# A change to a kernel

A Trainium2 kernel in raw Bass. Each change is traced through the code before it is run; then its result is given, and at the end why.

## The inputs

From the reference program:

~~~python
kernel_name = 'mk_decoder_postln_d1_seqx_r2_0a5fe8'
~~~

The reference program's inputs, by name, type and shape:

~~~text
x: float32 [16, 256, 512]
ctx_1024: float32 [16, 256, 512]
L0_attn_norm_w: float32 [512]
L0_attn_in_proj_w: float32 [2320, 512]
L0_attn_conv_w: float32 [1280, 4]
L0_attn_conv_b: float32 [1280]
L0_attn_dt_bias: float32 [16]
L0_attn_A_log: float32 [16]
L0_attn_D: float32 [16]
L0_attn_ssm_norm_w: float32 [1024]
L0_attn_out_proj_w: float32 [512, 1024]
L0_attn_post_norm_w: float32 [512]
L0_attn_gate_w: float32 [1376, 512]
L0_attn_up_w: float32 [1376, 512]
L0_attn_down_w: float32 [512, 1376]
L0_xattn_Wq: float32 [512, 512]
L0_xattn_bq: float32 [512]
L0_xattn_Wk: float32 [512, 512]
L0_xattn_bk: float32 [512]
L0_xattn_Wv: float32 [512, 512]
L0_xattn_bv: float32 [512]
L0_xattn_Wo: float32 [512, 512]
L0_xattn_bo: float32 [512]
L0_ffn_w1: float32 [2048, 512]
L0_ffn_b1: float32 [2048]
L0_ffn_w2: float32 [512, 2048]
L0_ffn_b2: float32 [512]
~~~

## The kernel

This version passes the check below. Parts that the changes do not touch are left out, as marked.

~~~python
import concourse.bass as bass
from concourse import mybir
from contextlib import ExitStack
F32 = mybir.dt.float32
F32R = mybir.dt.float32r
F16 = mybir.dt.float16
F8 = mybir.dt.float8e4
ALU = mybir.AluOpType
ACT = mybir.ActivationFunctionType
AX = mybir.AxisListType
P = 128
BATCH, SEQ, DM = 16, 256, 512
TOK = BATCH * SEQ
NT = 512
NP = TOK // NT
TT = NT // P
KD = DM // P
# ... lines 18 to 23 left out
RMS_EPS, LN_EPS = 1e-6, 1e-5
# ... lines 25 to 28 left out
HG = DM // P
HF = 4 * DM
KF = HF // P
# ... lines 32 to 41 left out
def step_0(i):
    return isinstance(i, int) and i == 0
def final(i):
    return isinstance(i, int) and i == NP - 1
def steps(eng, main):
    main(0)
    with eng.Fori(1, NP - 1) as i:
        main(i)
    main(NP - 1)
# ... lines 51 to 85 left out
class Shared:
    def __init__(self, nc, sem):
        sb = Place(nc, "sh")
        sb.start(ROOM)
        self.xf = sb("xf", [P, TT, DM])
        self.u_hi, self.u_lo = sb("u_hi", [P, KD, NT], F32R), sb("u_lo", [P, KD, NT], F32R)
        self.ident = sb("ident", [P, P])
        self.rms_eps, self.ln_eps, self.mhalf = sb("rms_eps", [P, TT]), sb("ln_eps", [P, TT]), sb("mhalf", [P, TT])
# ... lines 94 to 96 left out
        self.junk = sb("junk", [P, DM], mybir.dt.bfloat16)
# ... lines 98 to 103 left out
class Weights:
# ... lines 105 to 108 left out
        last = {}
# ... lines 110 to 163 left out
    def by_pool(self, pool, upto):
        G = self.nc.gpsimd
        for p in self.pieces[self.pool_next:upto]:
            pool.wait_ge(*p["hi_at"])
            G.tensor_tensor(p["lo"], p["staged"], p["hi"].bitcast(F32), ALU.subtract).then_inc(self.su.pool_lo, 1)
# ... lines 169 to 172 left out
AT_COLS = (("bq", HG), ("bk", HG), ("bv", DM), ("bo", DM), ("qscale", 1))
QM_COLS = (("b1", KF), ("b2", DM))
# ... lines 175 to 184 left out
def stage_mixer(nc, sem, su, sh, ps, x, h1, inp):
# ... lines 186 to 188 left out
    sb = Place(nc, "mx")
# ... lines 190 to 194 left out
    wout_hi, wout_lo = sb("wout_hi", [P, KI, DM], F32R), sb("wout_lo", [P, KI, DM], F32R)
# ... lines 196 to 206 left out
    xr = sb("xr", [P, TT, DM])
# ... lines 208 to 223 left out
    stats, mv = sb("stats", [P, 2, 6]), sb("mv", [P, 2, 2])
# ... lines 225 to 230 left out
    xf, u_hi, u_lo, ident, eps, mhalf, junk, ms, rs0, rs = (
        sh.xf, sh.u_hi, sh.u_lo, sh.ident, sh.rms_eps, sh.mhalf, sh.junk, sh.ms, sh.rs0, sh.rs)
    Y, BC, MISC = ps[4], ps[5:7], ps[7]
    CB = [ps[5], ps[6]] + [ps[n % 4] for n in range(2, NCONV)]
    def win(o, e):
        if o < DI:
            return wz_hi, wz_lo, slice(o, e)
        return wx_hi, wx_lo, slice(o - DI, e - DI)
# ... lines 239 to 253 left out
    names = ("bn x0 xr st dtp dtc dtt in G dat bc zp xt y out ss a nab ee u ln c rec c2 sp dt dta da dah dal "
# ... lines 255 to 258 left out
    def ahead(i):
        return isinstance(i, int) and i == NP - 1
# ... lines 261 to 264 left out
    def x_bank(c):
        return ps[2 + c] if c < 2 else MISC
    def sync(sp):
        xs, hs = tokens(x), tokens(h1)
        def main(i):
# ... lines 270 to 275 left out
            if final(i):
                sp.wait_ge(s["sl"], NCONV * NP)
                sp.wait_ge(s["G"], NP)
# ... lines 279 to 291 left out
    def scalar(act):
        A = nc.scalar.activation
        d = {k: v[:, :, :] for k, v in dts.items()}
        def square(i, t):
# ... lines 296 to 298 left out
            A(junk[:, :], xf[:, t, :], ACT.Square, scale=DM ** -0.5, accum_out=ms[:, t:t + 1]).then_inc(s["sq"], 1)
        def norm(i, t):
            act.wait_ge(s["r"], i + 1)
            A(xf[:, t, :], xf[:, t, :], ACT.Copy, scale=rs[:, t:t + 1]).then_inc(s["un"], 1)
# ... lines 303 to 308 left out
        def first(i):
            for t, waste in ((1, junk[:, :]), (2, zs[0][:, :])):
                act.wait_ge(*((s["x0"], 16) if t == 1 else (s["xf"], 16)))
                A(waste, xf[:, t, :], ACT.Square, scale=DM ** -0.5, accum_out=ms[:, t:t + 1]).then_inc(s["sq"], 1)
            norm(i, 0)
# ... lines 314 to 326 left out
        def silu(i, n):
            c = CH[n]
            act.wait_ge(s["cv"], 3 * NCONV * i + 3 * (n + 1))
            if n == 0:
                at(act, s["G"], i)
# ... lines 332 to 337 left out
        def zsilu(i, c):
# ... lines 339 to 341 left out
            A(zs[c % 2][:, :], MISC[:, :], ACT.Silu).then_inc(s["z"], 1)
        def take_dt(i):
            act.wait_ge(s["dtp"], i + 1)
            A(cT[:, :], MISC[:, :], ACT.Copy).then_inc(s["dtc"], 1)
# ... lines 346 to 356 left out
        def main(i):
# ... lines 358 to 372 left out
            for n in range(2, NCONV - 1):
                if n == NCONV - 4:
                    act.wait_ge(s["G"], i + 1)
                    at(act, s["M"], 2 * NH * i)
                    A(g0[:, :], MISC[:, :], ACT.Copy).then_inc(s["Ge"], 1)
# ... lines 378 to 387 left out
            for j in range(KI):
# ... lines 389 to 395 left out
                if j in (5, 6):
                    norm(i + 1, 2 * j - 10)
                    norm(i + 1, 2 * j - 9)
# ... lines 399 to 422 left out
    def gpsimd(pool):
        G = nc.gpsimd.tensor_tensor
        def first(i):
            at(pool, s["un"], TT * i)
            pool.wait_ge(s["sq"], TT * i + TT - 2)
            G(rs0[:, :], ms[:, :], eps[:, :], ALU.add).then_inc(s["r0"], 1)
            pool.wait_ge(s["r0"], i + 1)
            G(rs[:, :], rs0[:, :], mhalf[:, :], ALU.pow).then_inc(s["r"], 1)
        def add_squares(i, j):
            pool.wait_ge(s["gs"], 2 * KI * i + 2 * j + 2)
            at(pool, s["acc"], 7 * i + j - 1)
            G(acc[:, :], acc[:, :], sq[:, :], ALU.add).then_inc(s["acc"], 1)
        def main(i):
# ... lines 436 to 439 left out
            for h in range(NH):
                pool.wait_ge(s["sc"], NH * i + h + 1)
                G(m0[h % 4][:, :], m0[h % 4][:, :], g0[:, :], ALU.mult).then_inc(s["M"], 1)
                G(m1[h % 4][:, :], m1[h % 4][:, :], g1[:, :], ALU.mult).then_inc(s["M"], 1)
# ... lines 444 to 452 left out
            G(rg[:, :], v0[:, :], mhalf[:, :], ALU.pow).then_inc(s["rg"], 1)
            if not final(i):
                pool.wait_ge(s["xr"], 16 * i + 16)
            for n, t in () if final(i) else enumerate(OUT):
                pool.wait_ge(s["ho"], TT * i + n + 1)
                G(xr[:, t, :], xr[:, t, :], m0[t][:, :], ALU.add).then_inc(s["h1"], 1)
        pool.wait_ge(su.dve, dve_0 + 4)
        pool.wait_ge(s["r0"], 1)
        G(rs[:, :], rs0[:, :], mhalf[:, :], ALU.pow).then_inc(s["r"], 1)
        steps(pool, main)
    def vector(dve):
        V = nc.vector
# ... lines 465 to 471 left out
        def first(i):
            V.memset(eps[:, :], RMS_EPS).then_inc(su.dve, 1)
            V.memset(mhalf[:, :], -0.5).then_inc(su.dve, 1)
            V.memset(sh.ln_eps[:, :], LN_EPS).then_inc(su.dve, 1)
# ... lines 476 to 478 left out
            for n, t in enumerate((0, TT - 1)):
                dve.wait_ge(*((s["x0"], 16) if t == 0 else (s["xf"], 16)))
                V.bn_stats(stats[:, n, :], xf[:, t, :]).then_inc(s["bn"], 1)
                dve.wait_ge(s["bn"], 3 * n + 1)
                V.bn_aggr(mv[:, n, :], stats[:, n, :]).then_inc(s["bn"], 1)
                dve.wait_ge(s["bn"], 3 * n + 2)
                V.scalar_tensor_tensor(ms[:, t:t + 1], mv[:, n, 0:1], mv[:, n, 0:1], mv[:, n, 1:2], ALU.mult,
                                       ALU.add).then_inc(s["bn"], 1)
            dve.wait_ge(s["sq"], 2)
            dve.wait_ge(s["bn"], 6)
            V.tensor_scalar(rs0[:, :], ms[:, :], RMS_EPS, None, ALU.add).then_inc(s["r0"], 1)
# ... lines 490 to 499 left out
            V.tensor_tensor(w_dt[:, :, :], w_hi[:, :, cut].bitcast(F32), w_lo[:, :, cut].bitcast(F32), ALU.add).then_inc(su.dve, 1)
# ... lines 501 to 506 left out
        def conv(i, n):
# ... lines 508 to 511 left out
            for back in range(1, DCONV):
                if back > 1:
                    dve.wait_ge(s["cv"], 3 * NCONV * i + 3 * n + back - 1)
                V.scalar_tensor_tensor(dst[:, :, back:SEQ], src[:, :, 0:SEQ - back], conv_w[:, c, 3 - back:4 - back],
                                       dst[:, :, back:SEQ], ALU.mult, ALU.add).then_inc(s["cv"], 1)
        def scan(i, h):
# ... lines 518 to 522 left out
            V.tensor_tensor_scan(m0[h % 4][:, :], bank[:, :], eye0[:, :], 0.0, ALU.mult, ALU.add)
            V.tensor_tensor_scan(m1[h % 4][:, 0:P], bank[:, P:SEQ], ident[:, :], 0.0, ALU.mult, ALU.add)
            V.tensor_tensor_scan(m1[h % 4][:, P:2 * P], bank[:, SEQ + P:2 * SEQ], ident[:, :], 0.0, ALU.mult,
                                 ALU.add).then_inc(s["sc"], 1)
# ... lines 527 to 538 left out
        def dt_first(i):
            dve.wait_ge(s["dtt"], i + 1)
            V.tensor_tensor(d["a"], MISC[:, 0:TT * NH].rearrange("p (t h) -> p t h", h=NH), dt_bias[:, :, :],
                            ALU.add).then_inc(s["a"], 1)
            dve.wait_ge(s["a"], i + 1)
            V.scalar_tensor_tensor(d["nab"], d["a"], -1.0, d["a"], ALU.mult, ALU.min).then_inc(s["nab"], 1)
        def dt_second(i):
            dve.wait_ge(s["ee"], i + 1)
            V.tensor_scalar(d["u"], d["ee"], 1.0, None, ALU.add).then_inc(s["u"], 1)
            dve.wait_ge(s["u"], i + 1)
            V.scalar_tensor_tensor(d["c"], d["u"], -1.0, d["ee"], ALU.add, ALU.subtract).then_inc(s["c"], 1)
            V.reciprocal(d["rec"], d["u"]).then_inc(s["rec"], 1)
        def dt_third(i):
# ... lines 552 to 558 left out
            V.scalar_tensor_tensor(d["dt"], d["a"], 0.0, d["sp"], ALU.max, ALU.add).then_inc(s["dt"], 1)
# ... lines 560 to 563 left out
        def main(i):
# ... lines 565 to 599 left out
            for j in range(KI):
# ... lines 601 to 610 left out
                V.scalar_tensor_tensor(xc[:, j, :], xc[:, j, :], d_col[:, j:j + 1], Y[:, :], ALU.mult,
                                       ALU.add).then_inc(s["t"], 1)
# ... lines 613 to 630 left out
            V.tensor_scalar(v0[:, :], Y[:, 0:TT], 1.0 / DI, RMS_EPS, ALU.mult, ALU.add).then_inc(s["sse"], 1)
# ... lines 632 to 637 left out
            for t in range(TT) if final(i) else ():
                V.scalar_tensor_tensor(xr[:, t, :], ps[t][:, :], rg[:, t:t + 1], xr[:, t, :], ALU.mult,
                                       ALU.add).then_inc(s["h1"], 1)
        first(0)
        steps(dve, main)
    def tensor(pe):
        T = nc.tensor
# ... lines 645 to 655 left out
        def first(i):
            pe.wait_ge(su.dve, dve_0 + 6)
            for n in range(IDLE):
                T.matmul(MISC[:, :], daT[:, 0:P], daT[:, :], start=True, stop=True)
# ... lines 660 to 677 left out
        def z_in(i, c):
# ... lines 679 to 686 left out
            project(MISC, E_Z + P * c).then_inc(s["zp"], 1)
# ... lines 688 to 731 left out
        def dt_in(i):
# ... lines 733 to 738 left out
            for u in (u_hi, u_lo):
                for k in range(KD):
                    last = T.matmul(MISC[CW * k:CW * (k + 1), :], w_dt[:, k, :], u[:, k, :].bitcast(F32), start=u is u_hi,
                                    stop=u is u_lo)
            last.then_inc(s["dtp"], 1)
        def turn_dt(i):
            for t in range(TT):
                last = T.matmul(MISC[:, NH * t:NH * t + NH], cT[:, P * t:P * t + P], sel_dt, start=True, stop=True)
            last.then_inc(s["dtt"], 1)
        def main(i):
# ... lines 749 to 766 left out
            for b in range(2):
                o = SEQ * b
                T.matmul(MISC[:, o:o + SEQ], bT[:, o:o + P], cT[:, o:o + SEQ], start=True, stop=True)
                last = T.matmul(BC[1][:, P * b:P * b + P], bT[:, o + P:o + SEQ], cT[:, o + P:o + SEQ], start=True, stop=True)
            last.then_inc(s["G"], 1)
# ... lines 772 to 815 left out
def residual_statistics(nc, dve, s, i, r, stats, mv):
    for t in range(TT):
        dve.wait_ge(s["res"], TT * i + t + 1)
        nc.vector.bn_stats(stats[:, t, :], r[:, t, :]).then_inc(s["bn"], 1)
    for t in range(TT):
        dve.wait_ge(s["res"], TT)
        dve.wait_ge(s["bn"], TT * i + TT)
        nc.vector.bn_aggr(mv[:, t, :], stats[:, t, :]).then_inc(s["mv"], 1)
def residual_norm(nc, dve, s, i, r, stats, mv, rstd, out):
    residual_statistics(nc, dve, s, i, r, stats, mv)
    dve.wait_ge(s["rstd"], i + 1)
    for t in range(TT):
        nc.vector.tensor_scalar(out[:, t, :], r[:, t, :], mv[:, t, 0:1], rstd[:, t:t + 1], ALU.subtract,
                                ALU.mult).then_inc(s["ln"], 1)
def residual_rstd(nc, pool, s, i, mv, var, rstd, eps, mhalf):
    at(pool, s["ln"], TT * i)
    pool.wait_ge(s["mv"], TT * i + TT)
    nc.gpsimd.tensor_tensor(var[:, :], mv[:, :, 1], eps[:, :], ALU.add).then_inc(s["var"], 1)
    pool.wait_ge(s["var"], i + 1)
    nc.gpsimd.tensor_tensor(rstd[:, :], var[:, :], mhalf[:, :], ALU.pow).then_inc(s["rstd"], 1)
def stage_gated_mlp(nc, sem, su, sh, ps, prev, x, h1, x1, inp):
    me = Stage()
    smalls, dve_0 = su.stage(smalls=0, dves=0)
    sb = Place(nc, "gm")
# ... lines 840 to 848 left out
    def down_of(c):
        dn_hi[c], dn_lo[c] = sb(f"dn_hi{c}", [P, DM], F32R), sb(f"dn_lo{c}", [P, DM], F32R)
# ... lines 851 to 860 left out
    r = sb("r", [P, TT, DM])
    sb.start(SEG[5])
    xr = sb("xr", [P, TT, DM])
# ... lines 864 to 870 left out
    stats, mv = sb("stats", [P, TT, 6]), sb("mv", [P, TT, 2])
    var, rstd = sb("var", [P, TT]), sb("rstd", [P, TT])
    hf, u_hi, u_lo, ident, post_w, rms_eps, ln_eps, mhalf, junk, ms, rs0, rs = (
        sh.xf, sh.u_hi, sh.u_lo, sh.ident, sh.post_w, sh.rms_eps, sh.ln_eps, sh.mhalf, sh.junk, sh.ms, sh.rs0, sh.rs)
# ... lines 875 to 893 left out
    B = NP
    names = "hr xr st gt up dn sg m mh ml hx res bn mv var rstd ln".split()
# ... lines 896 to 902 left out
    def norm(dve, i, t):
        dve.wait_ge(s["rstd"], i + 1)
        nc.vector.tensor_scalar(r[:, t, :], r[:, t, :], mv[:, t, 0:1], rstd[:, t:t + 1], ALU.subtract,
                                ALU.mult).then_inc(s["ln"], 1)
    me.store, me.norm = store, norm
    def sync(sp):
        xs, hs, os = tokens(x), tokens(h1), tokens(x1)
        def main(i):
# ... lines 911 to 916 left out
            if final(i):
                me.nxt.load_small(sp)
                sp.wait_ge(s["hx"], TT * NP)
# ... lines 920 to 924 left out
                sp.wait_ge(s["ml"], KM * NP)
# ... lines 926 to 929 left out
        sp.wait_ge(prev.s["st"], 16 * NP)
        sp.wait_ge(*wt.lows())
        steps(sp, main)
    def scalar(act):
        A = nc.scalar.activation
        def stats_norm(i):
            act.wait_ge(s["xf"], 16 * (i + B) + 16)
            for t in range(TT):
                act.wait_ge(s["sq"], TT * (i + B) + t - 2)
                A(junk[:, :], hf[:, t, :], ACT.Square, scale=DM ** -0.5, accum_out=ms[:, t:t + 1]).then_inc(s["sq"], 1)
# ... lines 940 to 957 left out
        def main(i):
# ... lines 959 to 961 left out
            for j in range(KM):
                if step_0(i):
                    if j == 0:
                        act.wait_ge(prev.s["out"], KI * NP)
                    elif j == 2:
                        act.wait_ge(prev.s["st"], 16 * NP)
# ... lines 968 to 991 left out
    def gpsimd(pool):
        G = nc.gpsimd.tensor_tensor
        def first(i):
            pool.wait_ge(s["un"], TT * (i + B))
            pool.wait_ge(s["sq"], TT * (i + B) + TT - 2)
            G(rs0[:, :], ms[:, :], rms_eps[:, :], ALU.add).then_inc(s["r0"], 1)
            pool.wait_ge(s["r0"], i + B + 1)
            G(rs[:, :], rs0[:, :], mhalf[:, :], ALU.pow).then_inc(s["r"], 1)
        def main(i):
            pool.wait_ge(s["xr"], 16 * i + 16)
            pool.wait_ge(s["hr"], 16 * i + 16)
            for t in range(TT):
                G(r[:, t, :], r[:, t, :], xr[:, t, :], ALU.add).then_inc(s["hx"], 1)
# ... lines 1005 to 1009 left out
            residual_rstd(nc, pool, s, i, mv, var, rstd, ln_eps, mhalf)
        steps(pool, main)
    def vector(dve):
        V = nc.vector
# ... lines 1014 to 1028 left out
        def main(i):
            if step_0(i):
                wt.low(dve, split_by(0))
            for j in range(KM):
                product(i, j)
                if j == 0 and not step_0(i):
                    for t in range(TT):
                        me.norm(dve, i - 1, t)
                if step_0(i):
                    if j == 2:
                        dve.wait_ge(prev.s["st"], 16 * NP)
# ... lines 1040 to 1055 left out
            for t in range(TT):
                V.tensor_tensor(r[:, t, :], ps[t][:, :], r[:, t, :], ALU.add).then_inc(s["res"], 1)
            residual_statistics(nc, dve, s, i, r, stats, mv)
        steps(dve, main)
    def tensor(pe):
        T = nc.tensor
        def turn(i, k):
            if k == 0:
                if isinstance(i, int) and i == NP:
# ... lines 1065 to 1074 left out
        def project(bank, way, j, n):
            hi, lo, cut = gu_hi[j // 4], gu_lo[j // 4], slice(P * (j % 4), P * (j % 4) + n)
# ... lines 1077 to 1080 left out
        def gate_up(i, j):
# ... lines 1082 to 1084 left out
            if step_0(i) and j == 1:
                pe.wait_ge(prev.s["sse"], NP)
# ... lines 1087 to 1090 left out
        def down(i, j):
            n = rows(j)
            if j == 0 and step_0(i):
                pe.wait_ge(prev.s["h1"], TT * NP)
            elif j == 0:
                pe.wait_ge(s["res"], TT * i)
# ... lines 1097 to 1118 left out
def stage_attention(nc, sem, su, sh, ps, prev, x1, x2, inp):
# ... lines 1120 to 1123 left out
    sb = Place(nc, "at")
    w = {}
    def weight_of(n):
        w[n] = (sb(f"{n}_hi", [P, KD, DM], F32R), sb(f"{n}_lo", [P, KD, DM], F32R))
# ... lines 1128 to 1148 left out
    v = sb("v", [P, TT, DM])
# ... lines 1150 to 1153 left out
    r = sb("r", [P, TT, DM])
# ... lines 1155 to 1159 left out
    stats, mv = sb("stats", [P, TT, 6]), sb("mv", [P, TT, 2])
    var, rstd = sb("var", [P, TT]), sb("rstd", [P, TT])
    part = columns(cols, AT_COLS)
    bq, bk, bv, bo, qscale = (part[n] for n in ("bq", "bk", "bv", "bo", "qscale"))
    xf, u_hi, u_lo, ident, eps, mhalf = sh.xf, sh.u_hi, sh.u_lo, sh.ident, sh.ln_eps, sh.mhalf
    SC, PT, O, AB = ps[0:4], ps[4], ps[5], ps[6:8]
    B = 2 * NP
    pieces = []
    def weight(n, g):
        if n in ("wq", "wk"):
            e = slice(P * g, P * g + P)
# ... lines 1171 to 1179 left out
    names = ("cf xr st chi clo proj phi pout S nm e pt pte pv ou rinv rhi rlo rt rte rb on "
             "ohi olo hx res bn mv var rstd ln").split()
# ... lines 1182 to 1220 left out
    def before(i, slot, more=True):
# ... lines 1222 to 1258 left out
        V = nc.vector
# ... lines 1260 to 1264 left out
    me.projected = before(NP - 1, AHEAD) + TT
    me.load_small, me.load_context, me.constants = load_small, load_context, constants
    me.context_high, me.context_low = context_high, context_low
    def sync(sp):
# ... lines 1269 to 1272 left out
        def main(i):
            sp.wait_ge(prev.s["st"], 16 * NP - 16 if step_0(i) else 16 * NP)
# ... lines 1275 to 1279 left out
            if final(i):
                sp.wait_ge(s["clo"], KD * NP)
# ... lines 1282 to 1284 left out
            if step_0(i):
                prev.store(sp, NP - 1)
# ... lines 1287 to 1293 left out
        sp.wait_ge(s["st"], 16 * (NP - 1))
# ... lines 1295 to 1297 left out
        store(NP - 1)
    def scalar(act):
# ... lines 1300 to 1329 left out
        def round_out(i, g):
            act.wait_ge(s["on"], HG * i + g + 1)
            at(act, s["proj"], 0 if step_0(i) else before(i, 8) + 1)
            if step_0(i) and g == 0:
                act.wait_ge(prev.s["st"], 16 * NP)
# ... lines 1335 to 1343 left out
                    split_u(i + 1, TURN[n][0])
                if has(i, 2 * n, more):
                    round_qk(i, 2 * n)
                elif ahead(i, 2 * n) is not None:
                    me.nxt.relu(act, 0, ahead(i, 2 * n), bank(i, 2 * n))
                exp(i, n, 2)
                if n == 0 and not step_0(i):
                    heads_out(i - 1, HG - 1)
                elif n % 2 == 0 and n > 0:
                    heads_out(i, n // 2 - 1)
                if more and n in CTX:
                    context_high(act, i + 1, CTX[n][0])
                if not more and n == 3:
                    act.wait_ge(s["proj"], before(i, 4) + 1)
                    act.wait_ge(su.small, me.nxt.smalls)
                    me.nxt.wt.high(act, 1)
                exp(i, n, 3)
                if step_0(i):
                    wt.high(act, 13 + n)
                if n in TURN:
                    split_u(i + 1, TURN[n][1])
                if more and n in CTX:
                    context_high(act, i + 1, CTX[n][1])
                if out_in(i, n):
                    round_out(*out_in(i, n))
                if has(i, 2 * n + 1, more):
                    round_qk(i, 2 * n + 1)
                elif ahead(i, 2 * n + 1) is not None:
                    me.nxt.relu(act, 0, ahead(i, 2 * n + 1), bank(i, 2 * n + 1))
                if not more and n >= 3:
                    me.nxt.wt.high(act, min(2 * n - 3, 8) if n < 7 else 10)
        act.wait_ge(su.dve, dve_0 + 4)
        for n, slot in enumerate(FIRST):
            wt.high(act, 8 if n < 3 else 2 * n + 2)
            round_qk(-1, slot)
        steps(act, main)
        take_rT(NP - 1, (HG - 1,))
        heads_out(NP - 1, HG - 1)
        round_out(NP - 1, HG - 1)
        me.nxt.relu(act, 0, SL - NEXT, AB[1])
    def gpsimd(pool):
        G = nc.gpsimd.tensor_tensor
        def normed(i):
            residual_rstd(nc, pool, s, i, mv, var, rstd, eps, mhalf)
            pool.wait_ge(s["mv"], TT)
            pool.wait_ge(s["rstd"], i + 1)
            for t in range(TT):
                nc.gpsimd.tensor_scalar(r[:, t, :], r[:, t, :], mv[:, t, 0:1], rstd[:, t:t + 1], ALU.subtract,
                                        ALU.mult).then_inc(s["ln"], 1)
        def out_low(i, g):
            pool.wait_ge(s["ohi"], HG * i + g + 1)
            G(o_lo[:, g, :], o[:, g, :], o_hi[:, g, :].bitcast(F32), ALU.subtract).then_inc(s["olo"], 1)
        def main(i):
            if not step_0(i):
                out_low(i - 1, 2)
                out_low(i - 1, 3)
            if not final(i):
                for k in range(KD):
                    context_low(pool, i + 1, k)
            out_low(i, 0)
            if not step_0(i):
                normed(i - 1)
# ... lines 1406 to 1411 stand in the diff
        pool.wait_ge(su.small, smalls)
        steps(pool, main)
        out_low(NP - 1, HG - 1)
        normed(NP - 1)
    def vector(dve):
        V = nc.vector
        def split_u(i, k):
            dve.wait_ge(s["uhi"], KD * (i + B) + k + 1)
            V.tensor_tensor(u_lo[:, k, :], turned(k)[:, :], u_hi[:, k, :].bitcast(F32), ALU.subtract).then_inc(s["ulo"], 1)
        def take(i, slot):
            name, g = what(i, slot)
            if name == "o":
                dve.wait_ge(s["proj"], before(i, slot) + 1)
                residual(i - 1, g, bank(i, slot))
            elif name == "v":
                dve.wait_ge(s["proj"], before(i, slot) + 1)
                V.tensor_tensor(v[:, g, :], bank(i, slot)[:, :], bv, ALU.add).then_inc(s["pout"], 1)
            else:
                lo, hi, bias = (q_lo, q_hi, bq) if name == "q" else (k_lo, k_hi, bk)
                dve.wait_ge(s["phi"], rounded(i, slot) + 1)
                V.scalar_tensor_tensor(lo[:, g, :], bank(i, slot)[:, :], bias[:, g:g + 1], hi[:, g, :].bitcast(F32), ALU.add,
                                       ALU.subtract).then_inc(s["pout"], 1)
        def residual(i, t, src):
            dve.wait_ge(s["hx"], TT * i + t + 1)
            V.tensor_tensor(r[:, t, :], src[:, :], r[:, t, :], ALU.add).then_inc(s["pout"], 1)
        def statistics(i, t, count):
            dve.wait_ge(s["pout"], count)
            V.bn_stats(stats[:, t, :], r[:, t, :]).then_inc(s["bn"], 1)
        def gather(i):
            for t in range(TT):
                dve.wait_ge(s["pout"], TT)
                dve.wait_ge(s["bn"], TT * i + t + 1)
                V.bn_aggr(mv[:, t, :], stats[:, t, :]).then_inc(s["mv"], 1)
        def row_max(i, n, h):
            dve.wait_ge(s["S"], QS * i + n + 1)
            V.tensor_reduce(nm[:, 4 * n + h, :], SC[h][:, :].rearrange("p (t k) -> p t k", t=2), AX.X, ALU.max,
                            negate=True).then_inc(s["nm"], 1)
        def take_pT(i, n, h):
            dve.wait_ge(s["pt"], 4 * QS * i + 4 * n + h + 1)
            at(dve, s["pv"], QS * i + n)
            V.tensor_copy(pT[:, h, :, :].rearrange("p b q -> p (b q)"), PT[:, :]).then_inc(s["pte"], 1)
        def columns_of(groups, o=0):
            return slice(o + 4 * groups[0], o + 4 * groups[-1] + 4)
        def invert(i, groups):
            hi = columns_of(groups)
            dve.wait_ge(s["e"], 8 * QS * i + 16 * (groups[-1] + 1))
            V.reciprocal(rinv[:, :, hi], sums[:, :, hi]).then_inc(s["rinv"], 1)
        def halves(i, groups):
            hi, lo = columns_of(groups), columns_of(groups, AH)
            dve.wait_ge(s["rinv"], turns(i, groups) + 1)
            V.tensor_copy(r_hl[:, :, hi], rinv[:, :, hi]).then_inc(s["rhi"], 1)
            dve.wait_ge(s["rhi"], turns(i, groups) + 1)
            V.tensor_tensor(r_hl[:, :, lo], rinv[:, :, hi], r_hl[:, :, hi].bitcast(F32), ALU.subtract).then_inc(s["rlo"], 1)
        def normalise(i, g):
            dve.wait_ge(s["rb"], HG * i + g + 1)
            dve.wait_ge(s["ou"], HG * i + g + 1)
            V.tensor_tensor(o[:, g, :], AB[0][:, :], o[:, g, :], ALU.mult).then_inc(s["on"], 1)
        def main(i):
            more = not final(i)
            for n in range(QS):
                row_max(i, n, 0)
                row_max(i, n, 1)
                if n > 0:
                    take_pT(i, n - 1, 3)
                elif not step_0(i):
                    take_pT(i - 1, QS - 1, 3)
                row_max(i, n, 2)
                row_max(i, n, 3)
                if n in TURN:
                    split_u(i + 1, TURN[n][0])
                if has(i, 2 * n, more):
                    take(i, 2 * n)
                take_pT(i, n, 0)
                if step_0(i):
                    if n < TT:
                        wt.low(dve, 13 + n)
                elif n in (3, 4, 5):
                    t = (0, 1, 3)[n - 3]
# ... lines 1490 to 1497 stand in the diff
                    gather(i - 1)
                if spread_in(i, n):
                    normalise(*spread_in(i, n))
                elif n in TURN:
                    split_u(i + 1, TURN[n][1])
                whole = {2 * groups[-1] + 1: groups for groups in parts(i)}.get(n)
                if whole:
                    invert(i, whole)
                take_pT(i, n, 2)
                if whole:
                    halves(i, whole)
                if has(i, 2 * n + 1, more):
                    take(i, 2 * n + 1)
                if not more and n == 2:
                    me.nxt.constants(dve)
                elif not more and n >= 3:
                    me.nxt.wt.low(dve, min(2 * n - 5, 8))
        for n, slot in enumerate(FIRST):
            wt.low(dve, 8 if n < 3 else 2 * n + 2)
            take(-1, slot)
        steps(dve, main)
        n = NP - 1
        take_pT(n, QS - 1, 3)
        normalise(n, HG - 1)
        me.nxt.wt.low(dve, 10)
        for t in range(TT):
            dve.wait_ge(s["proj"], before(n, AHEAD) + t + 1)
            residual(n, t, LATE[t])
        for t in range(TT):
            statistics(n, t, before(n, AHEAD) + t + 1)
        gather(n)
    def tensor(pe):
        T = nc.tensor
        def turn(i, k):
            if k == 0:
                pe.wait_ge(s["xf"], 16 * (i + B) + 16)
            for t in range(TT):
                ins = T.transpose(turned(k)[:, P * t:P * t + P], xf[:, t, P * k:P * k + P], ident[:, :])
            ins.then_inc(s["T"], 1)
        def project(i, slot, half):
            name, g = what(i, slot)
            out = bank(i, slot)
            early = isinstance(i, int) and i < 0
            if half == 0:
                if early:
                    at(pe, s["pout"], before(i, slot) - 3)
                    pe.wait_ge(*wt.lows(slot - AHEAD))
                else:
                    pe.wait_ge(s["pout"], before(i, slot) - 1)
                    if step_0(i) and slot in (0, 4):
                        pe.wait_ge(*wt.lows(10 if slot == 0 else 11))
                if name == "o" and g == 0:
                    pe.wait_ge(*wt.lows(15))
                    pe.wait_ge(s["olo"], HG * i)
            if name == "q" and g == 0:
                pe.wait_ge(s["ulo"], KD * (i + 1 + B) + 2 * half + 2)
            elif name == "k" and g == 0:
                pe.wait_ge(s["clo"], KD * (i + 1) + 2 * half + 2)
            a, e = w[f"w{name}"], slice(P * g, P * g + P)
            hi, lo = {"q": (u_hi, u_lo), "k": (c_hi, c_lo), "v": (c_hi, c_lo), "o": (o_hi, o_lo)}[name]
            for k in range(2 * half, 2 * half + 2):
                if name in ("q", "k"):
                    last = mm3(nc, out[:, :], a[0][:, k, e], a[1][:, k, e], hi[:, k, :], lo[:, k, :], k == 0, k == KD - 1)
                else:
                    last = mm3(nc, out[:, :], hi[:, k, e], lo[:, k, e], a[0][:, k, :], a[1][:, k, :], k == 0, k == KD - 1)
            if half == 1:
                last.then_inc(s["proj"], 1)
        def scores(i, n):
# ... lines 1566 to 1574 left out
            for t in range(2):
                for part, (a, c) in enumerate(((q_hi, k_hi), (q_hi, k_lo), (q_lo, k_hi))):
                    for h in range(4):
                        rows = slice(AD * h, AD * h + AD)
# ... lines 1579 to 1601 left out
        def turn_r(i, groups):
            pe.wait_ge(s["rlo"], turns(i, groups) + 1)
# ... lines 1604 to 1609 left out
        def main(i):
            more = not final(i)
            for n in range(QS):
# ... lines 1613 to 1631 left out
                if turn_in(i, n):
                    if ahead(i, 2 * n):
                        pe.wait_ge(me.nxt.s["h8"], ahead(i, 2 * n))
# ... lines 1635 to 1653 left out
                elif ahead(i, 2 * n + 1) is not None:
                    if turn_in(i, n):
                        pe.wait_ge(s["rte"], turns(*turn_in(i, n)) + 1)
                    at(pe, me.nxt.s["h8"], ahead(i, 2 * n + 1) - 1)
                    me.nxt.chunk(pe, 0, ahead(i, 2 * n + 1), bank(i, 2 * n + 1), 0)
                turn_p(i, n, 1)
                if spread_in(i, n):
                    if ahead(i, 2 * n) is not None:
                        pe.wait_ge(me.nxt.s["h8"], ahead(i, 2 * n) + 1)
                    pe.wait_ge(s["pout"], before(i, 2 * n + 1, more))
                    spread(*spread_in(i, n))
                elif n in TURN:
                    pe.wait_ge(s["pout"], before(i, 2 * n + 1))
                    turn(i + 1, TURN[n][1])
                if has(i, 2 * n + 1, more):
                    project(i, 2 * n + 1, 1)
                elif ahead(i, 2 * n + 1) is not None:
                    me.nxt.chunk(pe, 0, ahead(i, 2 * n + 1), bank(i, 2 * n + 1), 1)
                turn_p(i, n, 2)
                pe.wait_ge(s["e"], 8 * QS * i + 8 * n + 8)
                if n + 1 < QS:
                    scores(i, n + 1)
                elif more:
                    scores(i + 1, 0)
        for slot in FIRST:
            project(-1, slot, 0)
            project(-1, slot, 1)
        pe.wait_ge(prev.s["res"], TT * NP)
        scores(0, 0)
        steps(pe, main)
        n = NP - 1
        def late(g):
            pe.wait_ge(s["olo"], HG * n + g + 1)
            for t in range(TT):
                last = mm3(nc, LATE[t][:, :], o_hi[:, g, P * t:P * t + P], o_lo[:, g, P * t:P * t + P],
                           w["wo"][0][:, g, :], w["wo"][1][:, g, :], g == 0, g == HG - 1)
                if g == HG - 1:
                    last.then_inc(s["proj"], 1)
        turn_p(n, QS - 1, 3)
        pe.wait_ge(s["pout"], before(n, AHEAD))
        pe.wait_ge(s["on"], HG * n + HG - 1)
        late(0)
        values(n, QS - 1)
        pe.wait_ge(me.nxt.s["h8"], SL - NEXT)
        turn_r(n, (HG - 1,))
        late(1)
        pe.wait_ge(s["on"], HG * n + HG - 1)
        spread(n, HG - 1)
        late(2)
        me.nxt.chunk(pe, 0, SL - NEXT, AB[1])
        late(3)
    me.sync, me.scalar, me.gpsimd, me.vector, me.tensor = sync, scalar, gpsimd, vector, tensor
    return me
def stage_quantised_mlp(nc, sem, su, sh, ps, prev, x2, out, inp):
    me = Stage()
    smalls, dve_0 = su.stage(smalls=1, dves=2)
    sb = Place(nc, "qm")
    w1_hi, w1_lo = [None] * KF, [None] * KF
    def first_of(n0, n1):
        for c in range(n0, n1):
            w1_hi[c], w1_lo[c] = sb(f"w1_hi{c}", [P, KD, P], F32R), sb(f"w1_lo{c}", [P, KD, P], F32R)
    sb.start(SEG[0])
    first_of(0, 8)
# ... lines 1717 to 1723 stand in the diff
    slots = [sb(f"stage{n}", [P, DM]) for n in range(8)]
    sb.start(SEG[2])
    first_of(8, 10)
    h8 = sb("h8", [P, KF, NT], F8)
    sb.start(SEG[3])
    y16 = sb("y16", [P, TT, DM], F16)
    sb.start(SEG[4])
    r = sb("r", [P, TT, DM])
    first_of(12, 16)
    w2q = sb("w2q", [P, KF, DM], F8)
    first_of(10, 12)
    part = columns(cols, QM_COLS)
    b1, b2 = part["b1"], part["b2"]
    xf, u_hi, u_lo, ident, eps, mhalf = sh.xf, sh.u_hi, sh.u_lo, sh.ident, sh.ln_eps, sh.mhalf
    pieces = [(inp["w1T"].rearrange("(k p) e -> p k e", p=P)[:, :, P * c:P * c + P], w1_hi[c][:, :, :],
               w1_lo[c][:, :, :], None) for c in range(KF)]
    pieces += [(inp["w2T"][P * c:P * c + P, :], w2q[:, c, :], None, None) for c in range(KF)]
    me.wt = wt = Weights(nc, su, [t[:, :] for t in slots], pieces, lambda n: n % 8)
    HB, YB, MISC = ps[4:7], ps[0:4], ps[7]
    B = 3 * NP
    EARLY = 8
    names = "xr st h h8 y y16 res bn mv var rstd ln".split()
    s = {**sh.s, **{k: sem(f"qm_{k}") for k in names}}
    me.s, me.smalls = s, smalls
    def load_small(sp):
        sp.dma_start(cols[:, :], inp["qm_cols"]).then_inc(su.small, 16)
    def load_tokens(sp, i):
        sp.wait_ge(s["T"], KD * (i + B) + KD)
        sp.dma_start(xf[:, :, :], tokens(x2)[i + 1]).then_inc(s["xf"], 16)
    def constants(dve):
        dve.wait_ge(su.small, smalls)
        nc.vector.tensor_copy(b2h[:, :], b2).then_inc(su.dve, 1)
        dve.wait_ge(su.dve, dve_0 + 1)
        nc.vector.tensor_copy(b2, b2h[:, :]).then_inc(su.dve, 1)
    def chunk(pe, i, c, bank, half=None):
        if half != 1:
            if step_0(i):
                pe.wait_ge(*wt.lows(c))
            if c == 0:
                pe.wait_ge(s["ulo"], KD * (i + B) + KD)
        for k in range(KD) if half is None else range(2 * half, 2 * half + 2):
            last = mm3(nc, bank[:, :], w1_hi[c][:, k, :], w1_lo[c][:, k, :], u_hi[:, k, :], u_lo[:, k, :], k == 0, k == KD - 1)
        if half != 0:
            last.then_inc(s["h"], 1)
    def relu(act, i, c, bank):
        act.wait_ge(s["h"], KF * i + c + 1)
        nc.scalar.activation(h8[:, c, :], bank[:, :], ACT.Relu, bias=b1[:, c:c + 1], saturate=False).then_inc(s["h8"], 1)
    me.load_small, me.constants, me.chunk, me.relu, me.load_tokens = load_small, constants, chunk, relu, load_tokens
    def sync(sp):
        xs, os = tokens(x2), tokens(out)
        def main(i):
            at(sp, s["st"], 16 * i)
            if step_0(i):
                wt.load(sp, len(pieces))
                sp.wait_ge(prev.s["proj"], prev.projected)
            else:
                sp.wait_ge(prev.s["st"], 16 * NP)
            sp.dma_start(r[:, :, :], xs[i]).then_inc(s["xr"], 16)
            if not step_0(i) and not final(i):
                load_tokens(sp, i)
            for t in range(TT) if final(i) else ():
                sp.wait_ge(s["ln"], TT * i + t + 1)
                sp.dma_start(os[i][:, t, :], r[:, t, :]).then_inc(s["st"], 16)
            if not final(i):
                sp.wait_ge(s["ln"], TT * i + TT)
                sp.dma_start(os[i], r[:, :, :]).then_inc(s["st"], 16)
        steps(sp, main)
        sp.wait_ge(s["st"], 16 * (NP - 1) + 16 * TT)
    def scalar(act):
        A = nc.scalar.activation
        h_count = act.alloc_register("qm_h_count")
        act.reg_mov(h_count, KF + 1)
        def split(i, k):
            if k == 0:
                act.wait_ge(s["h"], KF * i)
            act.wait_ge(s["T"], KD * (i + B) + k + 1)
            A(u_hi[:, k, :], MISC[:, :], ACT.Copy).then_inc(s["uhi"], 1)
        def main(i):
            at(act, s["y"], TT * i)
            for c in range(EARLY if step_0(i) else 0, KF):
                n = c - EARLY
                if step_0(i) and n < 2:
                    wt.high(act, 13 + 3 * n)
                wait_count(act, s["h"], KF * i + c + 1, h_count, 1)
                A(h8[:, c, :], HB[c % 3][:, :], ACT.Relu, bias=b1[:, c:c + 1], saturate=False).then_inc(s["h8"], 1)
                if step_0(i) and n >= 2:
                    wt.high(act, min(13 + 3 * n, 2 * KF))
            if not final(i):
                for k in range(KD):
                    split(i + 1, k)
        act.wait_ge(su.small, smalls)
        steps(act, main)
    def gpsimd(pool):
        G = nc.gpsimd.tensor_tensor
        def main(i):
            if not final(i):
# ... lines 1820 to 1830 stand in the diff
        def split(i, k):
            dve.wait_ge(s["uhi"], KD * (i + B) + k + 1)
            V.tensor_tensor(u_lo[:, k, :], MISC[:, :], u_hi[:, k, :].bitcast(F32), ALU.subtract).then_inc(s["ulo"], 1)
        def statistics(i, t):
            dve.wait_ge(s["res"], TT * i + t + 1)
            V.bn_stats(stats[:, t, :], r[:, t, :]).then_inc(s["bn"], 1)
            dve.wait_ge(s["bn"], TT * i + t + 1)
            V.bn_aggr(mv[:, t, :], stats[:, t, :]).then_inc(s["mv"], 1)
        def norm(i, t):
# ... lines 1840 to 1848 stand in the diff
                at(dve, s["res"], TT * i)
                V.tensor_tensor(y16[:, t, :], YB[t][:, :], b2[:, :], ALU.add).then_inc(s["y16"], 1)
                dve.wait_ge(s["y16"], TT * i + t + 1)
                V.tensor_tensor(r[:, t, :], y16[:, t, :], r[:, t, :], ALU.add).then_inc(s["res"], 1)
                if final(i):
# ... lines 1854 to 1863 stand in the diff
    def tensor(pe):
        T = nc.tensor
        most, all_of = pe.alloc_register("qm_h8_most"), pe.alloc_register("qm_h8_all")
        pe.reg_mov(most, 2 * KF - 2)
        pe.reg_mov(all_of, 2 * KF)
        def turn(i, k):
            if k == 0:
                pe.wait_ge(s["xf"], 16 * (i + B) + 16)
            else:
                pe.wait_ge(s["ulo"], KD * (i + B) + k)
            for t in range(TT):
                ins = T.transpose(MISC[:, P * t:P * t + P], xf[:, t, P * k:P * k + P], ident[:, :])
            ins.then_inc(s["T"], 1)
        def main(i):
            for c in range(EARLY if step_0(i) else 0, KF):
                at(pe, s["h8"], KF * i + max(c - 2, 0))
                chunk(pe, i, c, HB[c % 3])
            if not final(i):
                turn(i + 1, 0)
            at(pe, s["y16"], TT * i)
            if step_0(i):
# ... lines 1885 to 1890 stand in the diff
                    if t == 0 and step_0(i):
                        pe.wait_ge(*wt.highs(KF + c))
                    last = T.matmul(YB[t][:, :], h8[:, c, P * t:P * t + P], w2q[:, c, :], start=(c == 0),
                                    stop=(c == KF - 1))
                last.then_inc(s["y"], 1)
                if not final(i) and t + 1 < KD:
                    turn(i + 1, t + 1)
        steps(pe, main)
    me.sync, me.scalar, me.gpsimd, me.vector, me.tensor = sync, scalar, gpsimd, vector, tensor
    return me
def const_arrays():
    import numpy as np
    eye = np.eye(P, dtype=np.float32)
    zero = np.zeros_like(eye)
    sel = np.concatenate([np.eye(NH, dtype=np.float32)] * 2)
    sel4 = np.concatenate([np.repeat(np.eye(AH, dtype=np.float32), AD, axis=1)] * 2)
    sel_dt = np.tile(np.concatenate([np.zeros((P // KD - NH, NH), np.float32), np.eye(NH, dtype=np.float32)]), (KD, 1))
    sel4 = np.concatenate([sel4, np.zeros((P - 2 * AH, HG * P), np.float32)])
    return {"sel4": sel4, "qscale": np.full((P, 1), AD ** -0.5, np.float32), "ident": eye, "eye0": np.concatenate([eye, zero, eye, zero], axis=1), "sel": sel, "sel_dt": sel_dt}
def build(nc, inp, out):
    with ExitStack() as ctx:
        def sem(name):
            return ctx.enter_context(nc.semaphore(name))
        su, sh = Counts(sem), Shared(nc, sem)
        ps = [ctx.enter_context(nc.psum_tensor(f"ps{b}", [P, 512], F32)) for b in range(8)]
        h1 = nc.dram_tensor("h1_scratch", (TOK, DM), F32, kind="Internal").ap()
        x1 = nc.dram_tensor("x1_scratch", (TOK, DM), F32, kind="Internal").ap()
        x2 = nc.dram_tensor("x2_scratch", (TOK, DM), F32, kind="Internal").ap()
        mx = stage_mixer(nc, sem, su, sh, ps, inp["x"], h1, inp)
        gm = stage_gated_mlp(nc, sem, su, sh, ps, mx, inp["x"], h1, x1, inp)
        at = stage_attention(nc, sem, su, sh, ps, gm, x1, x2, inp)
        qm = stage_quantised_mlp(nc, sem, su, sh, ps, at, x2, out, inp)
        stages = (mx, gm, at, qm)
        mx.nxt, gm.nxt, at.nxt = gm, at, qm
        block = ctx.enter_context(nc.Block())
        @block.sync
        def _(sp):
            for stage in stages:
                stage.sync(sp)
        @block.scalar
        def _(act):
            for stage in stages:
                stage.scalar(act)
        @block.gpsimd
        def _(pool):
            for stage in stages:
                stage.gpsimd(pool)
        @block.vector
        def _(dve):
            for stage in stages:
                stage.vector(dve)
        @block.tensor
        def _(pe):
            for stage in stages:
                stage.tensor(pe)
def kernel(**inputs):
    import numpy as np
    import concourse.bacc as bacc
    from concourse.bass_utils import run_bass_kernel_spmd as run
    def rows(a, n):
        return np.ascontiguousarray(np.asarray(a).reshape(n, P).T)
    def spread(a, copies=1):
        return np.broadcast_to(np.tile(np.asarray(a), copies), (P, np.asarray(a).size * copies))
    n = {k: np.asarray(v) for k, v in inputs.items()}
    const = const_arrays()
    small = {
# ... lines 1957 to 1965 left out
        "b1": rows(n["L0_ffn_b1"], KF), "b2": spread(n["L0_ffn_b2"]),
# ... lines 1967 to 1969 left out
    arrays = {
        "x": n["x"].reshape(TOK, DM),
        "ctxT": n["ctx_1024"].reshape(TOK, DM).T,
# ... lines 1973 to 1986 left out
    out = nc.dram_tensor("out_0", (TOK, DM), F32, kind="ExternalOutput").ap()
    build(nc, ins, out)
    r = run(nc, [given], core_ids=[0])
    return r.results[0]["out_0"].reshape(BATCH, SEQ, DM)
~~~

## The check

Each version is built for the chip and then run in the instruction-level simulator with its race detector on. The run must end, and the outputs must be finite and agree with the reference within bounds. A version can fail by a data race, a semaphore race, a deadlock, NaN or inf, wrong values, a read of memory that it has not written, or a refusal by the build. The simulator fills memory that was never written with NaN and refuses most reads of bytes that still belong to an earlier tile.

## Change 1, to the kernel above

~~~diff
--- before.py
+++ after.py
@@ -1406,6 +1406,8 @@
             out_low(i, 1)
             if final(i):
                 out_low(i, 2)
+            if step_0(i):
+                pool.wait_ge(s["rlo"], 2)
             pool.wait_ge(s["xr"], 16 * i + 16)
             for t in range(TT):
                 G(r[:, t, :], r[:, t, :], bo[:, :], ALU.add).then_inc(s["hx"], 1)
@@ -1490,8 +1492,8 @@
                     statistics(i - 1, t, before(i, 5 + t) + 1)
                 take_pT(i, n, 1)
                 if step_0(i):
-                    if n < TT:
-                        prev.norm(dve, NP - 1, n)
+                    if n in (0, 1, 2, 4):
+                        prev.norm(dve, NP - 1, min(n, TT - 1))
                 elif n == 4:
                     statistics(i - 1, 2, before(i, 7) + 1)
                 elif n == 5:
@@ -1717,7 +1719,7 @@
     sb.start(SEG[1] - 4096)
     cols = sb("cols", [P, width_of(QM_COLS)])
     b2h = sb("b2h", [P, DM], F16)
-    stats, mv = sb("stats", [P, TT, 6]), sb("mv", [P, TT, 2])
+    stats, mv = sb("stats", [P, TT + 1, 6]), sb("mv", [P, TT, 2])
     var, rstd = sb("var", [P, TT]), sb("rstd", [P, TT])
     assert sb.offset <= SEG[1]
     sb.start(SEG[1])
@@ -1820,11 +1822,9 @@
                 residual_rstd(nc, pool, s, i, mv, var, rstd, eps, mhalf)
                 return
             for t in range(TT):
-                n = i + t + 1
                 pool.wait_ge(s["mv"], TT * i + t + 1)
-                G(var[:, t:t + 1], mv[:, t, 1:2], eps[:, t:t + 1], ALU.add).then_inc(s["var"], 1)
-                pool.wait_ge(s["var"], n)
-                G(rstd[:, t:t + 1], var[:, t:t + 1], mhalf[:, t:t + 1], ALU.pow).then_inc(s["rstd"], 1)
+                nc.gpsimd.tensor_scalar(rstd[:, t:t + 1], mv[:, t, 1:2], LN_EPS, -0.5, ALU.add,
+                                        ALU.pow).then_inc(s["rstd"], 1)
         steps(pool, main)
     def vector(dve):
         V = nc.vector
@@ -1840,9 +1840,27 @@
             dve.wait_ge(s["rstd"], i + t + 1)
             V.tensor_scalar(r[:, t, :], r[:, t, :], mv[:, t, 0:1], rstd[:, t:t + 1], ALU.subtract,
                             ALU.mult).then_inc(s["ln"], 1)
+        def last_block(i):
+            t, n = TT - 1, TT * i + TT
+            for half in range(2):
+                e = slice(DM // 2 * half, DM // 2 * (half + 1))
+                dve.wait_ge(s["y"], n + half)
+                V.tensor_tensor(y16[:, t, e], YB[t][:, e], b2[:, e], ALU.add).then_inc(s["y16"], 1)
+                dve.wait_ge(s["y16"], n + half)
+                V.tensor_tensor(r[:, t, e], y16[:, t, e], r[:, t, e], ALU.add).then_inc(s["res"], 1)
+                dve.wait_ge(s["res"], n + half)
+                V.bn_stats(stats[:, t + half, :], r[:, t, e]).then_inc(s["bn"], 1)
+                if half == 0:
+                    norm(i, t - 1)
+            dve.wait_ge(s["bn"], n + 1)
+            V.bn_aggr(mv[:, t, :], stats[:, t:t + 2, :]).then_inc(s["mv"], 1)
+            norm(i, t)
         def main(i):
             dve.wait_ge(s["xr"], 16 * i + 16)
             for t in range(TT):
+                if final(i) and t == TT - 1:
+                    last_block(i)
+                    return
                 if not final(i):
                     split(i + 1, t)
                 dve.wait_ge(s["y"], TT * i + t + 1)
@@ -1854,10 +1872,7 @@
                     statistics(i, t)
                     if t > 0:
                         norm(i, t - 1)
-            if final(i):
-                norm(i, TT - 1)
-            else:
-                residual_norm(nc, dve, s, i, r, stats, mv, rstd, r)
+            residual_norm(nc, dve, s, i, r, stats, mv, rstd, r)
         wt.low(dve, len(pieces))
         dve.wait_ge(su.dve, dve_0 + 2)
         steps(dve, main)
@@ -1885,6 +1900,14 @@
                 pe.wait_ge(prev.s["bn"], TT * NP)
             wait_count(pe, s["h8"], KF * i + KF - 2, most, KF)
             for t in range(TT):
+                if final(i) and t == TT - 1:
+                    for half in range(2):
+                        e = slice(DM // 2 * half, DM // 2 * (half + 1))
+                        for c in range(KF):
+                            last = T.matmul(YB[t][:, e], h8[:, c, P * t:P * t + P], w2q[:, c, e], start=(c == 0),
+                                            stop=(c == KF - 1))
+                        last.then_inc(s["y"], 1)
+                    return
                 for c in range(KF):
                     if t == 0 and c == KF - 2:
                         wait_count(pe, s["h8"], KF * i + KF, all_of, KF)
~~~

### Trace

1. The hunks, in order.
 - Attention Pool `main`: in block 0, a new `pool.wait_ge(s["rlo"], 2)` before the `xr` wait and the four `hx` adds into `r`.
 - Attention DVE `main`: in block 0, `prev.norm(dve, NP - 1, ...)` runs at n = 0, 1, 2, 4 instead of 0 to 3. It touches the gated stage's `r` and `ln`.
 - Quantised stage: `stats` grows from [P, 4, 6] to [P, 5, 6].
 - Its Pool, last block: the add and pow pair becomes one `tensor_scalar` into `rstd`; `var` is no longer touched there.
 - Its DVE: new `last_block`, using `YB[3]`, `y16`, `r`, `stats[:, 3:5]` and semaphores `y`, `y16`, `res`, `bn`, `mv`, `ln`. The final arm of the tail goes away.
 - Its PE, last block, t = 3: two halves of 256 columns into `YB[3]`, with one `y` increment each.

2. The `rlo` wait. Can block 0 hang on it? `rlo` is raised once per call of `halves(i, groups)` on DVE. `parts` is left out. Pool does `out_low(i, 0)` and `out_low(i, 1)` inside block i, but `out_low(i - 1, 2)` and `(i - 1, 3)` in the next block, so groups 0 and 1 are inverted apart from the later ones; this points to at least two parts. What Pool holds back is `hx`. Its printed reader is `residual(i - 1, ...)`, reached from `take` on an "o" slot, hence for block 0 only from block 1. `context_low(pool, 1, k)` and both `out_low` calls precede the wait in Pool's program. No printed path leads from `hx` back to block 0's `halves`. No cycle in the printed lines.

3. The moved norm. Values: n = 0, 1, 2 give t = 0, 1, 2; n = 4 gives `min(4, 3)` = 3, so every t is normalised once and `ln` reaches the same total. The `elif n == 4` below belongs to `if step_0(i)`, so it stays with later blocks. Could the delay hang? `round_out(0, 0)` on ScalarE waits for `prev.s["st"]` = 16 * NP, which needs the last norm. DVE reaches that norm after `take_pT(0, 4, 1)`, which needs work of n = 4 only up to ScalarE's second exp. A `round_out(0, 0)` at n = 3 would therefore block the exps of n = 4. But in later blocks `round_out` waits for `before(i, 8) + 1`, a project at slot 8, which PE issues at n = 4; so group 0 appears to come at n = 4 or later, after `exp(i, n, 3)`. At n = 4 the norm is already reachable. `out_in` and the sync lines around `prev.store` are left out, so this remains a small open risk.

4. Space. The region is 4096 bytes before `SEG[1]`: `cols` 528 * 4 = 2112, `b2h` 1024, `stats` 5 * 6 * 4 = 120, `mv` 32, `var` 16, `rstd` 16. The sum is 3320, so `assert sb.offset <= SEG[1]` holds with room for padding.

5. Pool's `tensor_scalar`. It reads `mv[:, t, 1:2]`, written by DVE's `bn_aggr` and guarded by `mv` at 28 + t + 1. Constants `LN_EPS` and -0.5 give the same function as `eps` and `mhalf`. All operands are in SBUF, as Pool needs, and `normed` uses the same instruction with SBUF scalars. `rstd` stands at 7 after seven blocks of `residual_rstd`, then rises by one per t: 8, 9, 10, 11. `norm(7, t)` waits for `i + t + 1`, the same values. No later wait uses `var`. The old pair's internal wait on `var` goes with the pair. Closed.

6. DVE counts in `last_block`, i = 7, t = 3, n = 32. Before it, three rounds leave `y16`, `res` and `bn` at 31. Half 0 raises each to 32 and half 1 to 33; the waits are 32 and 33. Each reader (the add after `y16`, `bn_stats` after `res`, `bn_aggr` after `bn` at 33) waits on its own producer. `norm(7, 2)` waits for `rstd` 10, which Pool gives after `mv` 31, raised by `statistics(7, 2)` in the preceding round. No hang there. `bn_aggr` takes two 6-value groups, stats 3 and 4, both just written and over equal counts of 256, so the mean and variance of 512 columns come out. One `mv` increment gives 32, which Pool's t = 3 wait needs. `ln` reaches 32 and sync's four per-t stores are satisfied. After `return`, the dropped `norm(i, TT - 1)` is replaced by the `norm(i, t)` in `last_block`; nonfinal blocks still call `residual_norm`.

7. PE counts. `y` is 31 after t = 2. Half 0 of t = 3 raises it to 32 and half 1 to 33, matching `dve.wait_ge(s["y"], n + half)`. The wait on `all_of` happens at t = 0, so all of `h8` is ready. `w2q[:, c, e]` and 256 columns are legal. Only turns guarded by `not final(i)` are skipped. The counts close.

8. The bank. Are the two halves kept apart between engines? `YB = ps[0:4]` and each `ps[b]` is [P, 512] F32, 2048 bytes, exactly one bank. Half 0 is columns 0 to 255 and half 1 columns 256 to 511 of the same bank, on all 128 partitions. PE issues:
 `last.then_inc(s["y"], 1)` for half 0, and then at once the 16 matmuls of half 1, the first with `start=(c == 0)`.
 There is no wait between the halves. On DVE, `dve.wait_ge(s["y"], 32)` passes the moment half 0 completes, and
 `V.tensor_tensor(y16[:, t, e], YB[t][:, e], b2[:, e], ALU.add)`
 reads the bank while PE writes its other half. Disjoint columns do not help: the Trainium skill, on the PSUM page, states that two engines in the same bank and 32-partition quadrant collide even at different addresses, that the hardware does not arbitrate, and that guarding must be by bank and quadrant. All four quadrants are shared here.

9. Does anything order them by accident? DVE could be late: at that point it finishes `norm(7, 1)` after `statistics(7, 2)`, a few 512-column operations. The t = 3 half 0 matmuls take 16 times 256 columns, and half 1 as long again. DVE would have to start its read after `y` = 33, and no wait requires that. Nor does PE wait for `y16` = 32 before half 1. So the DVE read of half 0 and the PE writes of half 1 are unordered. The `start=True` of half 1 also clears the written-bits of the whole bank under the read. That clears bits and not data, so the sum itself stays intact; the fault is the bank access.

10. Contrast with the other rounds: for t < 3, DVE reads `YB[t]` while PE writes `YB[t + 1]`, different banks. The old t = 3 was one group of 512 columns, read only after its last matmul. The new split is the sole printed place in this stage where a bank is read while it is being filled.

11. Weighing. Counts, space, operand legality and values close. The delayed norm has a small unseen hang risk, and the `rlo` wait shows no cycle. The bank shared by DVE's half 0 read and PE's half 1 writes is unordered on every schedule and overlaps on the likely one. The forecast is a PSUM bank conflict in the last block of the last stage. What remains in doubt is whether the detector judges by bank or only by overlapping bytes.

Verdict before the run: it fails with a data race (chance of passing: 33 in 100).

### Result

The version was refused by the build.

~~~text
AssertionError: tensor_scalar on nc.gpsimd: op0=add and op1=pow must each be one of bypass, add, subtract, mult, max, min, is_equal, is_gt, is_ge, is_le, is_lt, the Pool engine's TENSOR_SCALAR op set (neuron-cc: NCC_IXCG966 "Instruction engine check failed (Pool)"; a bit-vector op pair is a Vector-engine-only form there, NCC_IBIR766). not_equal and the bit-vector ops run on nc.vector.tensor_scalar; divide, pow, mod and abs_max on neither engine's tensor_scalar
  line 1960, in _: stage.gpsimd(pool)
  line 1828, in gpsimd: steps(pool, main)
  line 50, in steps: main(NP - 1)
  line 1826, in main: nc.gpsimd.tensor_scalar(rstd[:, t:t + 1], mv[:, t, 1:2], LN_EPS, -0.5, ALU.add,
~~~

## Trying a fix

The build refuses `tensor_scalar` on `nc.gpsimd` because its second operation, `ALU.pow`, is outside the listed Pool set; `ALU.add` is inside it. The traceback runs through `steps` to `main(NP - 1)` of the quantised stage, where the change folded `var` and `rstd` into one instruction. The operands are in SBUF, but that does not make the operation legal. The message rules out `pow` in `tensor_scalar` on both engines, so moving the instruction to DVE cannot help. Every other printed power is a Pool `tensor_tensor` with `mhalf`, and `normed` uses only `subtract` and `mult`. The repair must add `eps` into `var`, wait for that result, and raise it to `mhalf`. `var` enters this block at 7, so the waits are `i + t + 1`, from 8 to 11.

~~~diff
--- before.py
+++ after.py
@@ -1824,6 +1824,7 @@
             for t in range(TT):
                 pool.wait_ge(s["mv"], TT * i + t + 1)
-                nc.gpsimd.tensor_scalar(rstd[:, t:t + 1], mv[:, t, 1:2], LN_EPS, -0.5, ALU.add,
-                                        ALU.pow).then_inc(s["rstd"], 1)
+                G(var[:, t:t + 1], mv[:, t, 1:2], eps[:, t:t + 1], ALU.add).then_inc(s["var"], 1)
+                pool.wait_ge(s["var"], i + t + 1)
+                G(rstd[:, t:t + 1], var[:, t:t + 1], mhalf[:, t:t + 1], ALU.pow).then_inc(s["rstd"], 1)
         steps(pool, main)
     def vector(dve):
~~~

Both Pool instructions take forms already accepted in `residual_rstd`, and `rstd` still gains one increment per t, so the refusal goes and no space changes. The main risk is a fault it hid: DVE reads half 0 of `YB[3]` while PE may write half 1 in the same bank. A detector that judges by bank would report it; one that judges by bytes may not. The delayed norm and the `rlo` wait remain smaller risks. Chance of passing: 50 in 100.

The patched version failed with a data race.

~~~text
PsumBankConflict: PSUM bank conflict (core 0): DVE READ(ps3) and the earlier PE WRITE(ps3) both use PSUM bank 3, partitions 0-31, and nothing orders them: the earlier instruction is PE instruction #14056 and engine DVE is only synchronized with PE instructions through #14040. Two engines may not access one 2048-byte PSUM bank within the same 32-partition quadrant at the same time, reads included and whether or not their bytes overlap (here partitions 0-127 on PE and 0-127 on DVE): the bank is one single-ported RAM per partition and the hardware does not arbitrate. On trn2 the NEFF runs to completion and NRT reports TRAINIUM_NC_ERROR_TYPE_PSUM_COLLISION (NRT_EXEC_COMPLETED_WITH_ERR, code 1004), a colliding read can return corrupted data and a colliding Activation or DVE write is mostly dropped; measured for every pairing of a PE write, an Activation read or write and a DVE read or write in one block, clean across quadrants and across banks. Order the two with a semaphore wait, or put them on different banks. (neuron-cc's scheduler fences such pairs, in a pass concourse does not run; T
~~~

### A second try, on top of the first

The first cause was right: the refusal is gone, and the race it hid now shows, as steps 8 and 9 of the trace found. DVE's READ of `ps3` is the half 0 add on `YB[3]`. DVE is synchronized with PE through #14040, while the conflicting WRITE is #14056, 16 instructions on, which fits the last of half 1's 16 matmuls. Partitions 0-31 name the reported quadrant; both sides span 0-127. The end of the message is cut. Making PE wait for `y16` would order them but remove part of the overlap the split seeks, so half 1 gets its own bank. `HB[0]`, that is `ps[4]`, is free: its last reader is the relu of c = 15, and PE waits on `all_of` for every `h8` of block 7 at t = 0. Writer and reader must both change.

~~~diff
--- before.py
+++ after.py
@@ -1847,5 +1847,5 @@
                 e = slice(DM // 2 * half, DM // 2 * (half + 1))
                 dve.wait_ge(s["y"], n + half)
-                V.tensor_tensor(y16[:, t, e], YB[t][:, e], b2[:, e], ALU.add).then_inc(s["y16"], 1)
+                V.tensor_tensor(y16[:, t, e], (YB[t], HB[0])[half][:, e], b2[:, e], ALU.add).then_inc(s["y16"], 1)
                 dve.wait_ge(s["y16"], n + half)
                 V.tensor_tensor(r[:, t, e], y16[:, t, e], r[:, t, e], ALU.add).then_inc(s["res"], 1)
@@ -1906,5 +1906,5 @@
                         e = slice(DM // 2 * half, DM // 2 * (half + 1))
                         for c in range(KF):
-                            last = T.matmul(YB[t][:, e], h8[:, c, P * t:P * t + P], w2q[:, c, e], start=(c == 0),
+                            last = T.matmul((YB[t], HB[0])[half][:, e], h8[:, c, P * t:P * t + P], w2q[:, c, e], start=(c == 0),
                                             stop=(c == KF - 1))
                         last.then_inc(s["y"], 1)
~~~

DVE reads `ps3` after `y` = 32 while PE writes only `ps4`, and reads `ps4` after `y` = 33, so no bank is shared without order. Each half starts its own group, and no count or SBUF total changes. The reuse of `ps4` rests on the `all_of` wait, which covers its last ScalarE read. What remains is a fault the race hid: the two-group `bn_aggr`, or the new store and norm order in attention. These look sound. Chance of passing: 85 in 100.

The patched version passed the check.

The run confirms both repairs together: the build accepts the Pool pair, and no bank conflict is left with half 1 in `HB[0]`; the patched version was not run on a chip. It cures both faults and adds no wait between the halves, so their overlap stays possible. It gives up the fusion of add and pow into one Pool instruction. The delayed norm, the `rlo` wait and the two-group `bn_aggr` passed with the rest, and none was tested alone. The first try said that the repair must add `eps` into `var`; only the power had to leave `tensor_scalar`, since the message lists `add` as legal there. The second try's argument that `ps4` is free rests on `wait_count`, whose body is among the left-out lines.

## Why change 1 failed

The deciding rule comes from the build's message: both ops of a Pool `tensor_scalar` must be in the set that it lists, and `pow` is not, although a Pool `tensor_tensor` takes it. Before the change the power was `G(rstd[:, t:t + 1], var[:, t:t + 1], mhalf[:, t:t + 1], ALU.pow)`, where `G` is `nc.gpsimd.tensor_tensor`, and that form builds.

The refusal hid a second fault. Its rule, which the run confirmed and the Trainium skill's PSUM page also gives, is that two engines' accesses to one bank and 32-partition quadrant need an order even when their columns are disjoint. Before the change, each `YB[t]` was one group and `y` rose only after its last matmul, so DVE never read a bank that PE was still filling.

On a chip. The build refuses this version, so no program exists and nothing reaches a chip.

The trace in hindsight. Step 5 went wrong. It noted "the same function as `eps` and `mhalf`" and leaned on `normed` using a Pool `tensor_scalar`, without checking the pair of ops itself. No other printed `tensor_scalar` carries `ALU.pow`, which should have raised the question. The exact op set is printed only in the message. Step 11 repeated the error when it listed operand legality among the things that close.

Steps 8 and 9 hold: the run after the first try reported the race that they named. It also settled the doubt at the end of step 11, since the detector judges by bank and not by overlapping bytes. Step 11 still forecast the wrong result for this version, because a build refusal comes before any run.

To carry over. When a Pool `tensor_tensor` pair is fused into one `tensor_scalar`, check each ALU op against that instruction's allowed set on that engine; another `tensor_scalar` on Pool with different ops proves nothing for `pow`. When a PSUM result is split so that one engine reads a half while another fills the rest, put the halves in different banks or different 32-partition quadrants, or order the accesses.
